# A change to a kernel

A Trainium2 kernel in raw Bass. Each change is traced through the code before it is run; then its result is given, and at the end why.

## The inputs

The reference program's inputs, by name, type and shape:

~~~text
L0_attn_hidden_states: float32 [2, 1024, 256]
L0_attn_Wq: float32 [256, 256]
L0_attn_Wk: float32 [256, 256]
L0_attn_Wv: float32 [256, 256]
L0_attn_Wo: float32 [256, 256]
L0_attn_splat_positions: float32 [16, 8, 16]
L0_attn_splat_directions: float32 [16, 8, 16]
L0_attn_splat_log_scales: float32 [16, 8]
L0_attn_splat_log_amplitudes: float32 [16, 8]
L0_attn_directional_strength: float32 []
L0_attn_position_sensitivity: float32 []
L0_attn_gsa_strength: float32 []
L0_ffn_gate_w: float32 [256, 768]
L0_ffn_up_w: float32 [256, 768]
L0_ffn_down_w: float32 [768, 256]
L0_ffn_gate_scale: float32 [768]
L0_ffn_up_scale: float32 [768]
L0_ffn_down_scale: float32 [256]
L1_attn_memory: float32 [256, 128]
L1_attn_Wq: float32 [1024, 256]
L1_attn_Wk: float32 [1024, 128]
L1_attn_Wv: float32 [1024, 128]
L1_attn_Wo: float32 [256, 1024]
L1_attn_log_beta: float32 [8]
L1_attn_g_state: float32 [256]
L1_attn_b_state: float32 [256]
L1_attn_g_mem: float32 [128]
L1_attn_b_mem: float32 [128]
L1_ffn_ln1_w: float32 [256]
L1_ffn_ln2_w: float32 [256]
L1_ffn_kv_d_w: float32 [256, 64]
L1_ffn_q_d_w: float32 [256, 64]
L1_ffn_k_u_w: float32 [64, 128]
L1_ffn_v_u_w: float32 [64, 256]
L1_ffn_q_u_w: float32 [64, 128]
L1_ffn_rope_k_w: float32 [256, 128]
L1_ffn_rope_q_w: float32 [64, 128]
L1_ffn_o_w: float32 [256, 256]
L1_ffn_sh_gate: float32 [256, 128]
L1_ffn_sh_up: float32 [256, 128]
L1_ffn_sh_down: float32 [128, 256]
L1_ffn_r_gate: float32 [7, 256, 128]
L1_ffn_r_up: float32 [7, 256, 128]
L1_ffn_r_down: float32 [7, 128, 256]
L1_ffn_router_w: float32 [256, 7]
L1_ffn_router_b: float32 [7]
~~~

## The kernel

This version passes the check below. Parts that the changes do not touch are left out, as marked.

~~~python
from collections import deque
from contextlib import ExitStack, contextmanager
from itertools import islice
import numpy as np
import concourse.bass as bass
from concourse import mybir
F32 = mybir.dt.float32
F32R = mybir.dt.float32r
BF16 = mybir.dt.bfloat16
U32 = mybir.dt.uint32
ALU = mybir.AluOpType
ACT = mybir.ActivationFunctionType
X_AXIS = mybir.AxisListType.X
P = 128
B, S, D = 2, 1024, 256
# ... lines 16 to 23 left out
HH, NM = 8, 256
MC = NM // P
NE, NR = 8, 7
EPS = 1e-5
# ... lines 28 to 34 stand in the diff
    def __init__(self, nc, ctx, ins, out):
        self.nc, self.ctx, self.ins, self.out = nc, ctx, ins, out
        self.scopes = [ctx]
# ... lines 38 to 60 left out
    def ps(self, name, shape, dt=F32):
        self.n += 1
        n = int(np.prod(shape[1:]))
        t = self.scopes[-1].enter_context(self.nc.psum_tensor(f"{name}_{self.n}", [P, -(-n // 512) * 512], dt))
        dims = "abcd"[:len(shape) - 1]
        return t[:, 0:n].rearrange(f"p ({' '.join(dims)}) -> p {' '.join(dims)}",
                                   **dict(zip(dims, shape[1:]))) if len(dims) > 1 else t[:, 0:n]
# ... lines 68 to 92 left out
def products(e, out, pairs):
    last = None
    for n, (lhsT, rhs) in enumerate(pairs):
        last = e.matmul(out, lhsT, rhs, start=n == 0, stop=n == len(pairs) - 1)
# ... lines 97 to 99 left out
class Constants(Stage):
    def __init__(self, k):
        self.k = k
        k.ident = k.sb("ident", [P, P])
# ... lines 104 to 106 left out
        self.made = k.sem("constants")
    def pool(self, e):
        k, step = self.k, Steps(self.made)
# ... lines 110 to 113 left out
        e.wait_ge(self.made, step.n)
        def keep(t, compare, base, pattern, by_row, fill):
            step(e.affine_select(out=t, in_=t, compare_op=compare, fill=fill, base=base, pattern=pattern,
                                 channel_multiplier=by_row))
            e.wait_ge(self.made, step.n)
        keep(k.ident[:], ALU.not_equal, 0, [[-1, P]], 1, 1.0)
        for half in (0, HALF):
# ... lines 121 to 127 left out
        for half in (0, HALF):
            keep(k.mask_by[:, 1], ALU.not_equal, half + HALF - 1, [[0, 2], [0, HALF]], -1, BIG)
class Moments:
# ... lines 131 to 133 left out
        self.mean, self.var, self.half = k.sb("mean", [P, n]), k.sb("var", [P, n]), k.sb("half", [P, n])
# ... lines 135 to 137 left out
    def finish(self, e, step, done, count=1):
        st, mean, var, half = self.st, self.mean, self.var, self.half
        e.wait_ge(step.sem, step.n)
        step(e.tensor_tensor(mean[:], st[:, :, 1], st[:, :, 4], ALU.add))
        step(e.tensor_tensor(half[:], st[:, :, 1], st[:, :, 4], ALU.subtract))
        step(e.tensor_tensor(var[:], st[:, :, 2], st[:, :, 5], ALU.add))
        e.wait_ge(step.sem, step.n)
        step(e.tensor_scalar(mean[:], mean[:], 0.5, None, ALU.mult))
        step(e.tensor_tensor(half[:], half[:], half[:], ALU.mult))
        e.wait_ge(step.sem, step.n)
        step(e.tensor_scalar(half[:], half[:], 0.25, None, ALU.mult))
        e.wait_ge(step.sem, step.n)
        e.scalar_tensor_tensor(var[:], var[:], 1.0 / self.d, half[:], ALU.mult, ALU.add).then_inc(done, 1)
        e.wait_ge(done, count)
def half_root(k, e, var):
    return e.activation(var[:], var[:], ACT.Sqrt, bias=k.eps[:])
class FirstNorm(Stage):
# ... lines 155 to 160 left out
            self.xn = [k.sb("xn", [P, D]) for _ in range(2)]
            self.pt = [k.ps("pt", [P, DC, P]) for _ in range(2)]
# ... lines 163 to 180 left out
    def pe(self, e):
        k = self.k
        e.wait_ge(self.wvl_made, 1)
        for t in range(NT + 1):
            p = t % 2
            if t < NT:
# ... lines 187 to 189 left out
                for c in range(DC):
                    turn = e.transpose(self.pt[p][:, c, :], self.xn[p][:, c * P:(c + 1) * P], k.ident[:])
# ... lines 192 to 217 left out
        k, step = self.k, Steps(self.steps)
# ... lines 219 to 249 left out
        self.pos, self.dirs, self.half = (k.sb(n, [P, DC, P]) for n in ("pos", "dirs", "half"))
# ... lines 251 to 352 left out
        b, step = self.b, Steps(self.b_steps)
# ... lines 354 to 364 left out
        q, step = self.cols, Steps(self.steps)
# ... lines 366 to 429 left out
        self.gs, self.us, self.dsc = k.sb("gs", [P, FC]), k.sb("us", [P, FC]), k.sb("dsc", [P, D])
# ... lines 431 to 438 left out
        for _ in islice(self.left, count):
            pass
    def operations(self, e):
        unit, step = self.unit, Steps(self.steps)
# ... lines 443 to 468 left out
class SwiGLU(Stage):
# ... lines 470 to 476 left out
            self.py = [k.ps("py", [P, D]) for _ in range(2)]
# ... lines 478 to 481 left out
        self.gate_in, self.up_in, self.silu_made, self.fused, self.fh_made, self.fl_made, self.down_in, self.scaled, self.added = k.sems(
            "gate_in up_in silu_made fused fh_made fl_made down_in scaled added")
# ... lines 484 to 525 left out
    def dve(self, e):
        k, w = self.k, self.w
        for m in range(NB * FC + 1):
# ... lines 529 to 537 left out
            if m:
# ... lines 539 to 541 left out
                e.tensor_tensor(self.fl[(m - 1) % self.SLOTS][:], self.fz[(m - 1) % 3][:],
                                f32(self.fh[(m - 1) % self.SLOTS][:]), ALU.subtract).then_inc(self.fl_made, 1)
# ... lines 544 to 548 left out
    def scale(self, e, n):
        b = n % 2
        e.wait_ge(self.down_in, n + 1)
        if n >= 2:
            e.wait_ge(self.added, n - 1)
        e.tensor_tensor(self.y[b][:], self.py[b][:], self.w.dsc[:], ALU.mult).then_inc(self.scaled, 1)
    def pool(self, e):
        k = self.k
        for n in range(NT):
# ... lines 558 to 560 left out
            e.tensor_tensor(k.x[:, n, :], k.x[:, n, :], self.y[n % 2][:], ALU.add).then_inc(self.added, 1)
# ... lines 562 to 565 left out
        for part in self.parts:
            part.pe(e)
    def act(self, e):
        for part in self.parts:
            part.act(e)
    def dve(self, e):
        for part in self.parts:
            part.dve(e)
    def pool(self, e):
        for part in self.parts:
            part.pool(e)
    def sp(self, e):
        for part in self.parts:
# ... lines 579 to 582 left out
class AttentionOperands:
    def __init__(self, k, kinds, scope, early):
        self.early = early
# ... lines 586 to 592 left out
        self.qs = [k.sb_right(scope, "queries", [P, 2, S], F32R) for _ in range(early)]
# ... lines 594 to 596 left out
        for _ in range(self.early, 3):
# ... lines 598 to 606 left out
    def load(self, k, e, g):
        p = g % 3
        for w, (_, tile, at, first) in enumerate(self.of):
            u, q, keys = self.head(g, w), self.qs[p][:, tile, :], self.ks[p][:, tile, :]
            for t, r, src, n in ((q, 0, k.rec_q, 32), (q, 32, k.rec_q, 16), (keys, 0, k.rec_k, 16), (keys, 16, k.rec_k, 32)):
                e.dma_start(f32(t[at + r:at + r + n, :]), src[u, first:first + n, :]).then_inc(self.loaded[p], 16)
class AttentionStart(Stage):
    def __init__(self, k, t, records):
        self.k, self.t, self.records = k, t, records
        self.made = k.sem("made")
    def clear(self, e):
# ... lines 618 to 629 stand in the diff
        operands.others(k)
        self.negmax = [k.sb("negmax", [P, 2, 4, QT]) for _ in range(2)]
        self.rows = [k.sb("rows", [4 * QT, P], F32R) for _ in range(2)]
        self.probs = [k.sb("probs", [P, 4, block_width(*block)]) for block in BLOCKS]
        self.weighed = [k.sb("weighed", [P, 512]) for _ in range(2)]
        self.rec = [k.sb("rec", [P, 4, 4]) for _ in range(2)]
        self.tmp = [k.sb("tmp", [P, 4, 4, HD]) for _ in range(2 if operands.nk == 2 else 0)]
        self.px = [k.ps("px", [P, 2, 512]) for _ in range(2)]
# ... lines 638 to 644 stand in the diff
        self.k, self.ops, self.t, self.records = k, operands, t, records
        self.order = self.ORDERS[operands.nk]
        self.vals, self.heads = k.vals, k.heads
# ... lines 648 to 650 left out
        self.place_made = k.sem("place_made")
# ... lines 652 to 667 left out
        return max(n for n, (_, block) in enumerate(self.steps) if block == i)
# ... lines 669 to 673 left out
    def schedule(self):
# ... lines 675 to 678 left out
        for g in range(groups):
            ahead = self.maxima(g + 1) if g + 1 < groups else iter(())
            values += [(g, i) for i in range(n)]
            scores, halves = iter(self.steps), {"d": [(g - 1, 1), (g, 0)], "t": [(g - 1, 1), (g, 0)]}
            for later in range(g + 2 if g else self.ops.early, min(g + 3, groups)):
                yield "load", later, None, None
            for what in self.order if g else self.first():
# ... lines 686 to 695 left out
                elif what in "dt":
                    of, half = halves[what].pop(0)
                    if of >= 0:
                        yield "drain" if what == "d" else "turn", of, None, half
# ... lines 700 to 702 left out
        yield "drain", groups - 1, None, 1
        yield "turn", groups - 1, None, 1
    def first(self):
        order = self.order
        for _ in range(order[:order.index("d")].count("v")):
# ... lines 708 to 710 left out
        out, scores, late = "", 0, 0
        for what in order:
# ... lines 713 to 715 left out
            if what == "r":
                out += "m" * late
                late = 0
            out += what
            if what == "s":
                scores += 1
                if scores >= 16 and late:
                    out += "m"
                    late -= 1
        return out
    def width(self, i):
        half, j = self.blocks[i]
        return block_width(half, j), j >= 4 * half
    def sp(self, e):
        k, tl, t = self.k, self.ops, self.t
# ... lines 731 to 737 stand in the diff
                    self.records.wait_stored(e)
                tl.load(k, e, g)
            elif what == "rows":
                e.wait_ge(self.x_read, self.places(g, "rows", None))
                rows = f32(tl.qs[g % 3][STACK:STACK + HALF + 1:HALF, :, :]).rearrange("r w (t q) -> r (w t) q", t=QT)
                e.dma_start(rows, f32(t.rows[g % 2][:])).then_inc(self.row_sent, 16)
        for p in range(3):
            e.wait_ge(self.loaded[p], 16 * tl.PARTS * len(range(p, tl.groups, 3)))
        e.wait_ge(self.row_sent, 16 * tl.groups)
    def places(self, g, what, arg):
        at = self.units.index((what, g, None, arg))
# ... lines 749 to 755 stand in the diff
            if what in ("max", "rows", "turn"):
                places += 1
            if what == "max":
                width, parts = arg
                diag = [t * P + P == c + width for t, c in parts][0]
                if g > maxed:
                    e.wait_ge(self.loaded[p], 16 * ops.PARTS * (g // 3 + 1))
                    maxed = g
# ... lines 764 to 769 stand in the diff
                            at = HALF * n
                            to = px[:, n, 0:len(parts) * width].rearrange("p (s k) -> p s k", k=width)
                            e.matmul(to[:, :, width - P + HALF * side:width - HALF + HALF * side],
                                     k.mask_of[at:at + HALF, side, :], k.mask_by[at:at + HALF, side, 0:len(parts), :],
                                     start=side == 0, stop=False, skip_group_check=True)
                for s, (t, c) in enumerate(parts):
                    for n in range(2):
                        _, tile, at, _ = ops.of[w + n]
                        x = e.matmul(px[:, n, s * width:(s + 1) * width], ops.qs[p][at:at + STACK, tile, t * P:(t + 1) * P],
# ... lines 779 to 781 left out
            elif what == "rows":
                e.wait_ge(self.max_whole, g + 1)
                e.wait_ge(self.x_read, places - 1)
                e.matmul(px[0:4 * QT, 0, 0:P], tl.negmax[g % 2][:, 0].rearrange("p w t -> p (w t)"), k.ident[:],
                         start=True, stop=True).then_inc(self.x_in, 1)
            elif what == "scores":
                _, tile, at, _ = ops.of[w]
# ... lines 789 to 793 left out
                if scores >= 3:
                    e.wait_ge(self.exp_made, scores - 2)
                fresh = not ops.adds(w)
                e.matmul(tl.pss[scores % 3][:, 512 - width:512], ops.ks[p][at:at + STACK + 1, tile, j * P:(j + 1) * P],
                         ops.qs[p][at:at + STACK + 1, tile, q1 - width:q1], start=fresh, stop=True,
                         skip_group_check=not fresh).then_inc(self.scored, 1)
                scores += 1
            elif what == "values":
                half, j = self.blocks[arg]
                width, diag = self.width(arg)
                e.wait_ge(self.exp_made, 48 * g + self.last_step(arg) + 1)
                if diag:
                    e.wait_ge(self.cut, self.cuts(g, arg))
# ... lines 807 to 813 left out
            elif what == "turn":
                e.wait_ge(self.po_read, 2 * g + arg + 1)
                e.wait_ge(self.x_read, places - 2)
# ... lines 817 to 821 left out
    def act(self, e):
        tl, n = self.t, len(self.blocks)
        scores = 0
        for what, g, w, arg in self.units:
            if what == "scores":
                width, _ = self.width(arg)
                e.wait_ge(self.scored, scores + 1)
                if g:
                    e.wait_ge(self.summed, n * (g - 1) + arg + 1)
# ... lines 831 to 833 left out
            elif what == "drain":
                e.wait_ge(self.summed, n * g + 4 * (2 * arg + 1))
                if g:
                    e.wait_ge(self.x_in, self.places(g - 1, "turn", arg))
                e.activation(tl.weighed[arg][:], tl.po[:], ACT.Copy).then_inc(self.po_read, 1)
    def dve(self, e):
        tl = self.t
        places, turns, rec, most_steps = 0, 0, Steps(self.rec_steps), Steps(self.max_steps)
        for what, g, w, arg in self.units:
# ... lines 843 to 845 left out
            if what == "max":
# ... lines 847 to 849 left out
                e.wait_ge(self.x_in, places)
# ... lines 851 to 858 left out
            elif what == "rows":
                most = tl.negmax[g % 2]
                e.wait_ge(self.x_read, places - 1)
                least = e.tensor_tensor(most[:, 0, :, 4:QT], most[:, 0, :, 4:QT], most[:, 1, :, 0:4], ALU.min)
                if self.ops.nk == 2:
                    most_steps(least)
                    e.wait_ge(self.max_steps, most_steps.n)
                    e.tensor_tensor(most[:, 0, 3::-2, :], most[:, 0, 3::-2, :], most[:, 0, 0:3:2, :],
                                    ALU.subtract).then_inc(self.max_whole, 1)
                else:
                    least.then_inc(self.max_whole, 1)
                e.wait_ge(self.x_in, places)
                if g >= 2:
                    e.wait_ge(self.row_sent, 16 * (g - 1))
                e.tensor_copy(tl.rows[g % 2][:], px[0:4 * QT, 0, 0:P]).then_inc(self.x_read, 1)
            elif what == "turn":
                e.wait_ge(self.x_in, places)
# ... lines 876 to 878 left out
                part = tl.rec[turns % 2]
# ... lines 880 to 885 left out
                else:
                    if turns == 0:
                        self.records.wait_stored(e)
                    out = self.heads[:, 4 * g:4 * g + 4, 4 * arg:4 * arg + 4, :].rearrange("p w t d -> p t w d")
                e.tensor_tensor(out, ov[:, :, :, 0:HD], part[:].unsqueeze(3).to_broadcast([P, 4, 4, HD]),
                                ALU.mult).then_inc(self.x_read, 1)
                turns += 1
    def pool(self, e):
# ... lines 894 to 899 stand in the diff
            if what == "scores":
                width, diag = self.width(arg)
                if diag and steps % 48 == self.last_step(arg):
                    block = tl.probs[arg][:, :, 0:P]
# ... lines 904 to 907 left out
            elif what == "turn":
                if self.ops.nk == 2:
                    e.wait_ge(self.x_read, self.places(g, "turn", arg))
                    tmp = tl.tmp[turns % 2]
                    out = self.heads[:, 2 * g:2 * g + 2, 4 * arg:4 * arg + 4, :].rearrange("p w t d -> p t w d")
                    e.tensor_tensor(out, tmp[:, :, 0:2, :], tmp[:, :, 2:4, :], ALU.add).then_inc(self.head_out, 1)
                turns += 1
class OutputAndMemory(Stage):
# ... lines 916 to 932 left out
                self.py = [k.ps("py", [P, 2, D]) for _ in range(3)]
# ... lines 934 to 947 left out
    def pe(self, e):
        k = self.k
        def turn(t):
            e.wait_ge(self.o_made, t + 1)
            if t >= 3:
                e.wait_ge(self.added, t - 2)
            for c in range(DC):
                x = e.transpose(self.py[t % 3][:, 0, c * P:(c + 1) * P], self.o[t % 4][:, c * P:(c + 1) * P], k.ident[:])
            x.then_inc(self.turned, 1)
# ... lines 957 to 964 left out
        for t in range(NT):
# ... lines 966 to 968 left out
            products(e, self.py[t % 3][:, 1], [(self.ot[t % 4][:, c, :], self.w[:, c, :])
                                               for c in range(DC)]).then_inc(self.y_in, 1)
# ... lines 971 to 976 left out
        e.wait_ge(self.added, NT)
# ... lines 978 to 1024 left out
    def dve(self, e):
        k = self.k
        mem, of_x, of_h = Steps(self.mem_steps), Steps(self.x_steps), Steps(self.h_steps)
        for t in range(NT):
# ... lines 1029 to 1032 left out
            if t == 14:
# ... lines 1034 to 1038 left out
                for m in range(MC):
                    e.tensor_scalar(self.mn[:, m, :], self.mem[:, m, :], self.mm.mean[:, m:m + 1], self.mm.var[:, m:m + 1],
                                    ALU.subtract, ALU.mult).then_inc(self.mem_normed, 1)
            e.wait_ge(self.y_in, t + 1)
            e.tensor_tensor(k.x[:, t, :], k.x[:, t, :], self.py[t % 3][:, 1], ALU.add).then_inc(self.added, 1)
            if t:
                e.wait_ge(self.added, t)
                self.mx.start(e, k.x, of_x, [t - 1])
        e.wait_ge(self.mem_turned, 1)
        e.tensor_scalar(self.mt[:], self.pa[0][0][:, 0], self.gm[:], self.bm[:], ALU.mult, ALU.add).then_inc(self.mt_made, 1)
        e.wait_ge(self.added, NT)
# ... lines 1050 to 1061 left out
        for h in range(HH):
            for t in (2 * h, 2 * h + 1):
                e.tensor_scalar(k.h[:, t, :], k.x[:, t, :], self.mx.mean[:, t:t + 1], self.mx.var[:, t:t + 1],
                                ALU.subtract, ALU.mult).then_inc(self.h_made, 1)
            e.wait_ge(self.folded, h + 1)
            e.tensor_copy(k.to_out[:, h], self.pa[h % 2][2][:]).then_inc(self.c_out, 1)
# ... lines 1068 to 1077 left out
        e.tensor_tensor(k.rms[:], mean[:], var[:], ALU.add).then_inc(self.h_squares, 1)
        for n, root in enumerate((k.hop_scale, k.rms)):
            e.wait_ge(self.h_roots, n + 1)
            of_h(e.reciprocal(root[:], root[:]))
    def pool(self, e):
        for t in range(NT):
            if t >= 4:
                e.wait_ge(self.turned, t - 3)
            e.tensor_copy(self.o[t % 4][:].rearrange("p (h d) -> p h d", h=H),
# ... lines 1087 to 1093 stand in the diff
        self.n = self.CHAINS * self.GROUPS * self.STEPS
        chains = range(self.CHAINS)
        with k.scope():
            self.gs, self.bs = k.sb("gs", [P, DC]), k.sb("bs", [P, DC])
            self.carry, self.share, self.spread = k.sb("carry", [P, 128]), k.sb("share", [P, 8]), k.sb("spread", [P, 8])
            self.xn = [k.sb("xn", [P, D]) for _ in range(2)]
            self.xt = [k.sb("xt", [P, 2, DC, P]) for _ in chains]
            self.sw = [k.sb("sw", [P, 2, HH, NM]) for _ in range(self.CHAINS + 1)]
            self.ra, self.rp = [k.sb("ra", [P, NM, 2]) for _ in range(7)], [k.sb("rp", [P, NM, 2]) for _ in range(6)]
            self.top = [k.sb("top", [P, 16, 8]) for _ in chains]
            self.sums = k.sb("sums", [P, 16, 8])
            self.st = [[k.sb("st", [P, self.PAIRS, 6]) for _ in range(2)] for _ in chains]
            self.z = [[k.sb("z", [P, 16]) for _ in range(2)] for _ in chains]
            self.neg, self.tau, self.m2, self.root, self.rec, self.step, self.inv, self.w, self.y = (
# ... lines 1108 to 1114 stand in the diff
            "loaded consts tau_made xn_made state_in xt_made scored s_made top_made ra_made rp_made ra_read rp_read cut_made "
            "turned wt_made y_in y_out math")
        self.neg_made, self.asked, self.root_made = ([k.sem(n) for _ in chains] for n in "neg_made asked root_made".split())
        self.move_made = [k.sem("move_made") for _ in chains]
        self.summed, self.spread_made, self.pool_steps = k.sems("summed spread_made pool_steps")
    def tile(self, g, i):
        return 2 * (g % 4 + 4 * (g // 12)) + i
    def rounds(self, beat):
        return [(beat - 1 - r, r) for r in (2, 1, 0) if 0 <= beat - 1 - r < self.n]
    def ends(self, g):
        return 0 <= g < self.n and g // 4 % 3 == 2
    def begins(self, g):
# ... lines 1127 to 1132 stand in the diff
        return self.sw[g % 5][:, i, h, c * P:(c + 1) * P]
    def sp(self, e):
        e.dma_start(self.gs[:], self.k.ins["g_state"]).then_inc(self.loaded, 16)
        e.dma_start(self.bs[:], self.k.ins["b_state"]).then_inc(self.loaded, 16)
        e.wait_ge(self.loaded, 32)
    def pe(self, e):
        e.drain()
        k = self.k
        def turn(g, q):
            n = 8 * g + q
            e.wait_ge(self.cut_made, n + 1)
            if n >= 2:
                e.wait_ge(self.wt_made, n - 1)
            for h in range(2):
                for c in range(2):
                    x = e.transpose(self.pt[n % 2][:, 2 * h + c, :], self.view(g, q)[:, h, c * P:(c + 1) * P], k.ident[:])
            x.then_inc(self.turned, 1)
        def scores(g, i, half):
            n, step = 4 * g + 2 * i + half, g // 4 % 3
            if n >= 2:
                e.wait_ge(self.s_made, n - 1)
            if step:
                e.wait_ge(self.wt_made, 8 * (g - 4) + 4 * i + 2 * half + 2)
            else:
                e.wait_ge(self.xt_made, 2 * (g % 4 + 4 * (g // 12)) + i + 1)
            rhs = k.again if step else k.to_scores
            for h in range(4):
                for c in range(2):
# ... lines 1161 to 1206 stand in the diff
        def relus(g, r, q, n):
            c = g % 4
            e.wait_ge(self.neg_made[c], 4 * (g // 4) + r + 1)
            if n >= 7:
                e.wait_ge(self.ra_read, n - 6)
            for h in range(2):
                x = e.activation(self.ra[n % 7][:, :, h], self.view(g, q)[:, h, :], ACT.Relu,
                                 bias=self.neg[c][:, 2 * q + h:2 * q + h + 1])
            x.then_inc(self.ra_made, 1)
        def root(g, r):
            c = g % 4
            e.wait_ge(self.asked[c], 3 * (g // 4) + r + 1)
            e.activation(self.root[c][:], self.z[c][0][:] if r == 0 else self.y[c][:], ACT.Sqrt).then_inc(self.root_made[c], 1)
        def square(g, q):
            n = 8 * g + q
            e.wait_ge(self.turned, n + 1)
            e.activation(self.view(g, q).rearrange("p h n -> p (h n)"), self.pt[n % 2][:].rearrange("p a t -> p (a t)"),
                         ACT.Square).then_inc(self.wt_made, 1)
        def scores(g, i, half):
            n = 4 * g + 2 * i + half
            e.wait_ge(self.scored, n + 1)
            if self.ends(g - 5):
                e.wait_ge(self.y_in, self.tile(g - 5, i) + 1)
# ... lines 1230 to 1236 left out
            x.then_inc(self.cut_made, 1)
        for beat in self.beats():
            rounds = {r: g for g, r in self.rounds(beat)}
# ... lines 1240 to 1249 stand in the diff
            for q in range(self.BY_ACT):
                if 1 in rounds:
                    relus(rounds[1], 1, q, ra)
                    ra += 1
            if w is not None:
                scores(w, 0, 1)
            for q in range(self.BY_ACT):
# ... lines 1257 to 1264 stand in the diff
                if 2 in rounds and q < self.PAIRS:
                    cut(rounds[2], q)
                if 2 in rounds and q >= 2:
                    square(rounds[2], q - 2)
                if q == 4:
                    if w is not None:
# ... lines 1271 to 1276 stand in the diff
        e.memset(self.carry[:], 1.0).then_inc(self.consts, 1)
        for n in range(8):
            e.memset(self.share[:, n:n + 1], -1.0 / (n + 1)).then_inc(self.consts, 1)
# ... lines 1280 to 1283 left out
        def state(g):
            for i in range(2):
# ... lines 1286 to 1288 left out
                e.tensor_scalar(self.xn[n % 2][:], k.h[:, n, :], k.hop_mean[:, n:n + 1], k.hop_scale[:, n:n + 1],
                                ALU.subtract, ALU.mult).then_inc(self.xn_made, 1)
        def most(g, r):
# ... lines 1292 to 1294 left out
            e.tensor_scalar(self.tau[c][:], self.neg[c][:], -1.0, 0.0, ALU.mult, ALU.add).then_inc(self.tau_made, 1)
# ... lines 1296 to 1308 left out
        def spread(g):
# ... lines 1310 to 1313 left out
            e.tensor_tensor(self.sums[:], self.sums[:], self.spread[:].unsqueeze(1).to_broadcast([P, 16, 8]),
                            ALU.add).then_inc(self.spread_made, 1)
        state(0)
        for beat in self.beats():
            rounds = {r: g for g, r in self.rounds(beat)}
# ... lines 1319 to 1327 left out
    def start(self, e, g):
        e.wait_ge(self.top_made, 16 * (g + 1))
        e.tensor_tensor_scan(self.sums[:].rearrange("p h n -> p (h n)"), self.carry[:],
                             self.top[g % 4][:].rearrange("p h n -> p (h n)"), 0.0, ALU.mult,
                             ALU.add).then_inc(self.summed, 1)
# ... lines 1333 to 1335 left out
    def newton(self, e, g, r, step, read_a, read_p):
# ... lines 1337 to 1340 left out
        neg, m2, root, rec, move, inv, w, y = (t[c][:] for t in (
# ... lines 1342 to 1345 left out
        step(e.tensor_tensor(by_pool, by_pool, neg[:, 2 * self.BY_ACT:], ALU.add))
        at = step.n
        yield
        e.wait_ge(self.math, at)
        step(e.tensor_tensor(m2, m, m, ALU.mult))
        at = step.n
        yield
        e.wait_ge(self.math, at)
# ... lines 1354 to 1366 stand in the diff
            at = step.n
            step(e.scalar_tensor_tensor(w, m, 2.0, m_old, ALU.mult, ALU.add))
            e.wait_ge(self.move_made[c], 2 * (g // 4) + r)
            step(e.reciprocal(inv, move))
            at_inv = step.n
            yield
            e.wait_ge(self.math, at)
            step(e.tensor_tensor(y, z_old, z, ALU.subtract))
            at = step.n
            yield
            e.wait_ge(self.math, at)
            e.wait_ge(self.math, at_inv)
            step(e.tensor_tensor(y, y, inv, ALU.mult))
            at = step.n
            yield
            e.wait_ge(self.math, at)
            step(e.scalar_tensor_tensor(y, w, -2.0 / 3.0, y, ALU.mult, ALU.add))
            at = step.n
            yield
            e.wait_ge(self.math, at)
            step(e.scalar_tensor_tensor(y, z, -1.0, y, ALU.add, ALU.mult))
            at = step.n
            yield
            e.wait_ge(self.math, at)
            step(e.tensor_tensor(y, y, inv, ALU.mult))
            at = step.n
            yield
            e.wait_ge(self.math, at)
            step(e.scalar_tensor_tensor(y, y, -3.0, m2, ALU.mult, ALU.add))
            at = step.n
            yield
            e.wait_ge(self.math, at)
            e.tensor_scalar(y, y, 0.0, None, ALU.max).then_inc(self.asked[c], 1)
            yield
            e.wait_ge(self.root_made[c], 3 * (g // 4) + r + 1)
            step(e.tensor_tensor(rec, root, m, ALU.add))
            at = step.n
            yield
            e.wait_ge(self.math, at)
            step(e.reciprocal(rec, rec))
            at = step.n
            yield
            e.wait_ge(self.math, at)
            step(e.scalar_tensor_tensor(move, z, -1.0, rec, ALU.add, ALU.mult))
        at = step.n
        yield
        e.wait_ge(self.math, at)
        x = e.scalar_tensor_tensor(neg, move, -1.0 / NM, neg, ALU.mult, ALU.add)
        x.then_inc(self.neg_made[c], 1)
    def dve(self, e):
        e.drain()
        k = self.k
        step = Steps(self.math)
        self.bn_a, self.bn_p = 0, 0
        e.wait_ge(self.loaded, 32)
        e.wait_ge(self.consts, 18)
        def finish(ops):
            for _ in ops:
                pass
        def moments(g, r, between):
            st = self.st[g % 4][r % 2]
            pool, act = range(self.BY_ACT, self.PAIRS), range(self.BY_ACT)
            for q in [*pool, *act] if r == 2 else [*act, *pool]:
                if q < self.BY_ACT:
                    e.wait_ge(self.ra_made, self.bn_a + 1)
                    e.bn_stats(st[:, q, :], self.ra[self.bn_a % 7][:].rearrange("p n h -> p (n h)")).then_inc(self.ra_read, 1)
                    self.bn_a += 1
                else:
                    e.wait_ge(self.rp_made, self.bn_p + 1)
# ... lines 1436 to 1461 stand in the diff
        for beat in self.beats():
            rounds = {r: g for g, r in self.rounds(beat)}
            w = beat if beat < self.n else None
# ... lines 1465 to 1495 stand in the diff
    PARTS = ((0, 0), (1, 0), (0, 1), (1, 1))
    stores_go_on = True
    def __init__(self, k, operands, place):
# ... lines 1499 to 1508 left out
            self.xn = [k.sb("xn", [P, D]) for _ in range(8)]
# ... lines 1510 to 1512 left out
            self.pt = [k.ps("pt", [P, DC, P]) for _ in range(2)]
# ... lines 1514 to 1524 left out
        self.th, self.tl = parts[:4], parts[4:]
    def sp(self, e):
        k, ops = self.k, self.operands
        e.dma_start(self.ln1[:], k.ins["ln1_w"]).then_inc(self.ln_loaded, 16)
        for n, src, _ in self.names:
# ... lines 1530 to 1532 left out
        for i in range(NB):
            for n, (s, c) in enumerate(self.PARTS):
                scratch, h0 = (k.rec_q, k.rec_k)[s], (i // 2) * H + c * 8
                e.wait_ge(self.tl_made, 4 * i + n + 1)
                for r, t in ((0, self.th), (HD, self.tl)):
                    e.dma_start(scratch[h0:h0 + 8, r:r + HD, (i % 2) * 512:(i % 2) * 512 + 512],
                                f32(t[n])).then_inc(self.sent[n], 16)
# ... lines 1540 to 1546 stand in the diff
            e.wait_ge(self.sent[n], 32 * NB)
    def pe(self, e):
        k, hi, lo = self.k, self.hi, self.lo
        def turn(t):
            if t % 8 < 4 and t < 4:
                e.wait_ge(self.xn_by_dve, t + 1)
            else:
                e.wait_ge(self.xn_by_act, t - 3)
            if t >= 2:
                e.wait_ge(self.xl_made, DC * (t - 1))
            for c in range(DC):
                x = e.transpose(self.pt[t % 2][:, c, :], self.xn[t % 8][:, c * P:(c + 1) * P], k.ident[:])
            x.then_inc(self.turned, 1)
# ... lines 1560 to 1570 left out
        def part(i, n):
# ... lines 1572 to 1612 left out
    def act(self, e):
# ... lines 1614 to 1622 left out
        def norm(t):
            if t >= 8:
                e.wait_ge(self.turned, t - 7)
            e.activation(self.xn[t % 8][:], k.h[:, t, :], ACT.Copy, scale=k.rms[:, t:t + 1]).then_inc(self.xn_by_act, 1)
# ... lines 1627 to 1637 left out
        def part(i, n):
# ... lines 1639 to 1651 left out
        for n, _, _ in self.names[1:]:
# ... lines 1653 to 1677 left out
    def dve(self, e):
        k = self.k
        def low(t):
            i, ts = t // 4, slice(t % 4 * P, (t % 4 + 1) * P)
            e.wait_ge(self.xh_made, DC * (t + 1))
            for c in range(DC):
                e.scalar_tensor_tensor(self.xl[i % 2][:, c, ts], self.pt[t % 2][:, c, :], self.ln1[:, c:c + 1],
                                       f32(self.xh[i % 2][:, c, ts]), ALU.mult, ALU.subtract).then_inc(self.xl_made, 1)
        def latents(i):
            e.wait_ge(self.dh_made, i + 1)
            e.tensor_tensor(self.dl[i % 2][:], self.pd[:], f32(self.dh[i % 2][:]), ALU.subtract).then_inc(self.dl_made, 1)
# ... lines 1689 to 1697 left out
        def rest(i, n):
            m = 4 * i + n
            e.wait_ge(self.th_made, m + 1)
            e.scalar_tensor_tensor(self.tl[n], self.ta[m % 2][:], 1.0 if self.PARTS[n][0] else HD ** -0.5,
                                   f32(self.th[n]), ALU.mult, ALU.subtract).then_inc(self.tl_made, 1)
        for t in range(4):
            e.tensor_scalar(self.xn[t][:], k.h[:, t, :], k.rms[:, t:t + 1], None, ALU.mult).then_inc(self.xn_by_dve, 1)
# ... lines 1705 to 1707 left out
        for m, (n, _, _) in enumerate(self.names):
            e.wait_ge(self.hi_made, m + 1)
            e.tensor_tensor(self.lo[n][:], self.raw[n][:], f32(self.hi[n][:]), ALU.subtract).then_inc(self.lo_made, 1)
# ... lines 1711 to 1732 left out
        rest(NB - 1, 3)
    def pool(self, e):
        ops = self.operands
# ... lines 1736 to 1741 stand in the diff
            e.wait_ge(self.tb_made, m + 1)
            e.tensor_tensor(self.ta[m % 2][:], self.ta[m % 2][:], self.tb[m % 2][:], ALU.add).then_inc(self.summed, 1)
class OutputAndExperts(Stage):
    TURN, LOGITS = 9, 11
    def __init__(self, k):
# ... lines 1747 to 1758 left out
            self.xn = [k.sb("xn", [P, D]) for _ in range(8)]
# ... lines 1760 to 1769 left out
                self.pt = [k.ps("pt", [P, DC, P]) for _ in range(2)]
                self.pl = [k.ps("pl", [P, 64]) for _ in range(2)]
            self.pg, self.pu = [k.ps("pg", [P, 512]) for _ in range(2)], [k.ps("pu", [P, 512]) for _ in range(2)]
            self.py = [k.ps("py", [P, D]) for _ in range(4)]
        (self.wo_loaded, self.small_loaded, self.loaded, self.dw_loaded, self.o_made, self.o_turned, self.ot_made,
# ... lines 1775 to 1777 left out
         self.y_in, self.y_read) = k.sems(
# ... lines 1779 to 1791 left out
    def pe(self, e):
        k = self.k
        def turn(t):
            e.wait_ge(self.o_made, t + 1)
            if t >= 4:
                e.wait_ge(self.added, t - 3)
            for c in range(DC):
                x = e.transpose(self.po[t % 4][:, 0, c * P:(c + 1) * P], self.o[t][:, c * P:(c + 1) * P], k.ident[:])
            x.then_inc(self.o_turned, 1)
# ... lines 1801 to 1929 left out
        k, step, stats = self.k, Steps(self.steps), Steps(self.stats)
# ... lines 1931 to 2025 left out
def stages(k):
    first = k.used()
# ... lines 2028 to 2032 left out
    k.h, half = place[:, 0:NT * D].rearrange("p (t d) -> p t d", t=NT), place[:, NT * D:]
    k.hop_mean, k.hop_scale, k.rms = k.sb("hop_mean", [P, NT]), k.sb("hop_scale", [P, NT]), k.sb("rms", [P, NT])
    out = [Constants(k)]
    with ExitStack() as kept:
        with k.scope():
# ... lines 2038 to 2055 left out
            last = OutputAndMemory(k)
# ... lines 2057 to 2071 left out
def two_layer_kernel(nc, ins, out):
    with ExitStack() as ctx:
        k = Kernel(nc, ctx, ins, out)
        todo = stages(k)
# ... lines 2076 to 2187 left out
~~~

## The check

Each version is built for the chip and then run in the instruction-level simulator with its race detector on. The run must end, and the outputs must be finite and agree with the reference within bounds. A version can fail by a data race, a semaphore race, a deadlock, NaN or inf, wrong values, a read of memory that it has not written, or a refusal by the build. The simulator fills memory that was never written with NaN and refuses most reads of bytes that still belong to an earlier tile. The race detector takes semaphore waits and drains, with what follows from them, as order. Queue order serves between TensorE's matmuls and transposes, except in the row-tile case below; on another engine it does not order a compute instruction's write after an earlier compute instruction's read, whatever the distance. It also counts as data races, when nothing orders them, two engines on one PSUM bank and 32-partition quadrant, reads included; two matmuls from different row tiles of one tiling mode into one bank and quadrant; and two Pool instructions in which different Q7 cores both read or both write the same 16 partitions, the cores being counted from each operand's start partition. A wait on an engine's compute instruction covers its earlier compute instructions. Most reads of SBUF or PSUM bytes last written under another tensor's name are refused, padding included.

## Change 1, to the kernel above

~~~diff
--- before.py
+++ after.py
@@ -28,7 +28,7 @@
 BIG = -3.0e38
 REC = 64
 HALF = P // 2
-STACK = 48
+STACK = HALF - 1
 def f32(x):
     return x.bitcast(F32)
 class Kernel:
@@ -618,12 +618,13 @@
         t = self.t
         self.records.wait_stored(e)
         for p in range(t.early):
+            e.memset(f32(t.qs[p][:]), 0.0).then_inc(self.made, 1)
             e.memset(f32(t.ks[p][:]), 1.0).then_inc(self.made, 1)
     def sp(self, e):
         t = self.t
         self.records.wait_stored(e)
         for p in range(t.early):
-            e.wait_ge(self.made, p + 1)
+            e.wait_ge(self.made, 2 * (p + 1))
             t.load(self.k, e, p)
 class AttentionTiles:
     def __init__(self, k, operands):
@@ -638,7 +639,7 @@
         self.pss = [k.ps("pss", [P, 512]) for _ in range(3)]
         self.po = k.ps("po", [P, 512])
 class Attention(Stage):
-    ORDERS = {1: "msmssmsvsmsmssvvdsmsmssssmsssmsmssvsmmssvsmssvmssdvsmsmvsssmvssmsmvsmssvsssvrtssstsss", 2: "mmsssmsmmsssvvmssmsssmsssmsdsmssvmsssmvmssvvdmssmsvsmssvssmstsstsmssmssvmsssvvrssvsss"}
+    ORDERS = {1: "mmsssvmssmsvmsssmvsmsssmsssdmssstsmssmvmsssmvsmsvvdssmsmvsssmvmsssmvssmsvsssrtsssvsss", 2: "mmssvmsmssvmssmsvsmsssmsmsssvsmdsssmvsmssmvsmssvsmsvsmssdmsmssvmsssmvsssvrsssttsssvss"}
     CHUNKS = ((P, ((0, 0), (4, 512))), (2 * P, ((1, 0), (5, 512))), (3 * P, ((2, 0),)), (3 * P, ((6, 512),)),
               (512, ((3, 0),)), (512, ((7, 512),)), (512, ((4, 0),)), (512, ((5, 0),)), (512, ((6, 0),)), (512, ((7, 0),)))
     def __init__(self, k, operands, t, records):
@@ -731,7 +732,7 @@
         for what, g, _, _ in self.units:
             if what == "load":
                 if g < 3:
-                    e.wait_ge(self.place_made, g + 1 - tl.early)
+                    e.wait_ge(self.place_made, 2 * (g + 1 - tl.early))
                 else:
                     e.wait_ge(self.scored, 48 * (g - 2))
                 if g == tl.groups // B:
@@ -749,7 +750,7 @@
         return sum(u[0] in ("max", "rows", "turn") for u in self.units[:at + 1])
     def pe(self, e):
         k, tl, ops = self.k, self.t, self.ops
-        places, scores, maxed = 0, 0, -1
+        places, scores, maxed, std_place = 0, 0, -1, {}
         for what, g, w, arg in self.units:
             p = g % 3
             px = tl.px[places % 2]
@@ -764,6 +765,10 @@
                 if places > 2:
                     e.wait_ge(self.x_read, places - 2)
                 fresh = not ops.adds(w)
+                if fresh:
+                    std_place[arg] = places
+                else:
+                    assert places == std_place[arg] + 2
                 if diag and fresh:
                     for side in range(2):
                         for n in range(2):
@@ -894,6 +899,7 @@
         tl, n = self.t, len(self.blocks)
         turns = 0
         for p in range(self.ops.early, 3):
+            e.memset(f32(self.ops.qs[p][:]), 0.0).then_inc(self.place_made, 1)
             e.memset(f32(self.ops.ks[p][:]), 1.0).then_inc(self.place_made, 1)
         steps = 0
         for what, g, w, arg in self.units:
@@ -1087,7 +1093,8 @@
                           self.heads[:, t // QT * H:(t // QT + 1) * H, t % QT, :]).then_inc(self.o_made, 1)
 class Hopfield(Stage):
     CHAINS, GROUPS, STEPS, ROUNDS = 4, 2, 3, 3
-    BY_ACT = 4
+    BY_ACT = 3
+    RESULTS = (((0, 0, 0, 1, 1, 1, 1, 1, 1, 1, 1), (4, 1, 1, 1, 1, 1, 1, 1, 1, 0, 0), (4, 1, 1, 1, 1, 1, 1, 1, 1, 0, 0), (4, 1, 1, 1, 1, 1, 1, 1, 1, 0, 0), (4, 1, 1, 1, 1, 1, 1, 1, 1, 0, 0), (8,)), ((0,), (16,), (16,), (16, 0, 0, 2, 2, 2, 2, 2, 2, 2, 2)))
     PAIRS = 8
     def __init__(self, k):
         self.k = k
@@ -1108,7 +1115,7 @@
                 [k.sb(n, [P, 16]) for _ in chains] for n in "neg tau m2 root rec step inv w y".split())
             self.pss = [k.ps("pss", [P, 4, NM]) for _ in range(2)]
             self.pt = [k.ps("pt", [P, 4, P]) for _ in range(2)]
-            self.pz = [k.ps("pz", [P, D]) for _ in range(2)]
+            self.pz = [k.ps("pz", [P, 2, D]) for _ in range(2)]
         (self.loaded, self.consts, self.tau_made, self.xn_made, self.state_in, self.xt_made, self.scored, self.s_made, self.top_made,
          self.ra_made, self.rp_made, self.ra_read, self.rp_read, self.cut_made, self.turned, self.wt_made,
          self.y_in, self.y_out, self.math) = k.sems(
@@ -1127,6 +1134,21 @@
         return g < self.n and g // 4 % 3 == 0
     def beats(self):
         return range(self.n + self.CHAINS)
+    def added(self, beat):
+        early, late = {12: [(8, 0)], 13: [(8, 1)], 14: [(9, 0), (9, 1)], 15: [(10, 0)], 16: [(10, 1), (11, 0)], 25: [(20, 1)], 26: [(21, 1)]}, {16: [(11, 1)], 24: [(20, 0)], 25: [(21, 0)], 26: [(22, 0), (22, 1)], 27: [(23, 0)]}
+        return early.get(beat, ()), late.get(beat, ())
+    def results(self, beat):
+        before, among = [], [[] for _ in range(self.PAIRS + 2)]
+        for last, table in zip((self.n // 2, self.n), self.RESULTS):
+            first = last - self.CHAINS
+            todo = [(g, i, h) for g in range(first, last) for i in range(2) for h in range(HH)]
+            if 0 <= beat - first - 3 < len(table):
+                at = sum(map(sum, table[:beat - first - 3]))
+                counts = table[beat - first - 3]
+                before, at = todo[at:at + counts[0]], at + counts[0]
+                for q, count in enumerate(counts[1:]):
+                    among[q], at = todo[at:at + count], at + count
+        return before, among
     def view(self, g, q):
         return self.sw[g % 5][:, q // 4, 2 * (q % 4):2 * (q % 4) + 2, :]
     def turned_view(self, g, i, h, c):
@@ -1161,46 +1183,44 @@
                     lhsT = self.turned_view(g - 4, i, 4 * half + h, c) if step else self.xt[g % 4][:, i, c, :]
                     x = e.matmul(self.pss[n % 2][:, h, :], lhsT, rhs[:, 4 * half + h, c, :], start=c == 0, stop=c == 1)
             x.then_inc(self.scored, 1)
-        def result(g, i):
+        def result(g, i, h):
             n = self.tile(g, i)
-            state = max(m for m in range(min(g + 6, self.n)) if self.begins(m))
-            e.wait_ge(self.wt_made, 8 * g + 4 * i + 4)
-            e.wait_ge(self.xt_made, self.tile(state, i) + 1)
-            if n >= 2:
+            e.wait_ge(self.wt_made, 8 * g + 4 * i + h // 2 + 1)
+            if h == 0 and n >= 2:
                 e.wait_ge(self.y_out, n - 1)
-            for h in range(HH):
-                for c in range(2):
-                    x = e.matmul(self.pz[i][:], self.turned_view(g, i, h, c), k.to_out[:, h, c, :],
-                                 start=(h, c) == (0, 0), stop=(h, c) == (HH - 1, 1))
-            x.then_inc(self.y_in, 1)
+            for c in range(2):
+                x = e.matmul(self.pz[i][:, 1, :], self.turned_view(g, i, h, c), k.to_out[:, h, c, :],
+                             start=(h, c) == (0, 0), stop=(h, c) == (HH - 1, 1))
+            if h == HH - 1:
+                x.then_inc(self.y_in, 1)
         def state(g, i):
             n = self.tile(g, i)
             e.wait_ge(self.xn_made, n + 1)
             if n >= 2:
                 e.wait_ge(self.xt_made, n - 1)
-            if self.ends(g - 6):
-                e.wait_ge(self.y_out, self.tile(g - 6, i) + 1)
             for c in range(DC):
-                x = e.transpose(self.pz[i][:, c * P:(c + 1) * P], self.xn[n % 2][:, c * P:(c + 1) * P], k.ident[:])
+                x = e.transpose(self.pz[i][:, 0, c * P:(c + 1) * P], self.xn[n % 2][:, c * P:(c + 1) * P], k.ident[:])
             x.then_inc(self.state_in, 1)
         for i in range(2):
             state(0, i)
         for beat in self.beats():
+            before, among = self.results(beat)
             if beat < self.n:
                 scores(beat, 0, 0)
                 scores(beat, 0, 1)
             if self.begins(beat + 1):
                 for i in range(2):
                     state(beat + 1, i)
+            for part in before:
+                result(*part)
             if beat < self.n:
                 scores(beat, 1, 0)
                 scores(beat, 1, 1)
-            for i in range(2):
-                if self.ends(beat - 4):
-                    result(beat - 4, i)
-                if 0 <= beat - 3 < self.n:
-                    for q in range(4 * i, 4 * i + 4):
-                        turn(beat - 3, q)
+            for q in range(self.PAIRS + 2):
+                if q < self.PAIRS and 0 <= beat - 3 < self.n:
+                    turn(beat - 3, q)
+                for part in among[q]:
+                    result(*part)
     def act(self, e):
         e.drain()
         ra = 0
@@ -1240,10 +1260,10 @@
             last = {r: g for g, r in self.rounds(beat - 1)}
             w = beat if beat < self.n else None
             for q in range(self.BY_ACT):
-                if 2 in rounds:
+                if 2 in rounds and beat <= self.n:
                     relus(rounds[2], 2, q, ra)
                     ra += 1
-                if q == 1 and 0 in last:
+                if q == 1 and 0 in last and beat <= self.n:
                     root(last[0], 0)
             if w is not None:
                 scores(w, 0, 0)
@@ -1257,8 +1277,8 @@
                 if 0 in rounds:
                     relus(rounds[0], 0, q, ra)
                     ra += 1
-            if 2 in rounds:
-                root(rounds[2], 2)
+                if q == 1 and 2 in rounds:
+                    root(rounds[2], 2)
             if w is not None:
                 scores(w, 1, 0)
             for q in range(self.PAIRS + 2):
@@ -1271,6 +1291,13 @@
                         scores(w, 1, 1)
                     if 1 in rounds:
                         root(rounds[1], 1)
+                if q == 6 and beat >= self.n:
+                    for n in range(self.BY_ACT):
+                        if 1 in rounds:
+                            relus(rounds[1], 2, n, ra)
+                            ra += 1
+                    if 0 in rounds:
+                        root(rounds[0], 0)
     def pool(self, e):
         e.drain()
         k = self.k
@@ -1354,13 +1381,15 @@
         x = e.scalar_tensor_tensor(z, m2, 256.0, st[:, :, 2], ALU.mult, ALU.add)
         if r == 0:
             x.then_inc(self.asked[c], 1)
+            yield
             step(e.reciprocal(rec, m))
+            for _ in range(8):
+                yield
+            e.wait_ge(self.root_made[c], 3 * (g // 4) + 1)
+            step(e.tensor_tensor(root, z, root, ALU.subtract))
             at = step.n
             yield
-            e.wait_ge(self.root_made[c], 3 * (g // 4) + 1)
-            step(e.tensor_tensor(root, z, root, ALU.subtract))
-            yield
-            e.wait_ge(self.math, step.n)
+            e.wait_ge(self.math, at)
             step(e.tensor_tensor(move, root, rec, ALU.mult))
         else:
             step(x)
@@ -1436,26 +1465,27 @@
                     e.bn_stats(st[:, q, :], self.rp[self.bn_p % 6][:].rearrange("p n h -> p (n h)")).then_inc(self.rp_read, 1)
                     self.bn_p += 1
                 next(between, None)
-                next(between, None)
-            finish(between)
-        def largest(g, i, half):
+                if g + r + 1 >= self.n:
+                    next(between, None)
+        def largest(g, i, half, between):
             n = 4 * g + 2 * i + half
             e.wait_ge(self.s_made, n + 1)
             for h in range(4 * half, 4 * half + 4):
                 e.max(self.top[g % 4][:, 8 * i + h, :], self.sw[g % 5][:, i, h, :]).then_inc(self.top_made, 1)
+                next(between, None)
         def state(g, i):
             n = self.tile(g, i)
             e.wait_ge(self.state_in, n + 1)
             if g >= 12:
                 e.wait_ge(self.scored, 4 * (g - 11))
             for c in range(DC):
-                x = e.tensor_scalar(self.xt[g % 4][:, i, c, :], self.pz[i][:, c * P:(c + 1) * P], self.gs[:, c:c + 1],
+                x = e.tensor_scalar(self.xt[g % 4][:, i, c, :], self.pz[i][:, 0, c * P:(c + 1) * P], self.gs[:, c:c + 1],
                                     self.bs[:, c:c + 1], ALU.mult, ALU.add)
             x.then_inc(self.xt_made, 1)
         def result(g, i):
             n = self.tile(g, i)
             e.wait_ge(self.y_in, n + 1)
-            e.tensor_tensor(k.x[:, n, :], k.x[:, n, :], self.pz[i][:], ALU.add).then_inc(self.y_out, 1)
+            e.tensor_tensor(k.x[:, n, :], k.x[:, n, :], self.pz[i][:, 1, :], ALU.add).then_inc(self.y_out, 1)
         for i in range(2):
             state(0, i)
         late = iter(())
@@ -1465,31 +1495,31 @@
             if 2 in rounds:
                 moments(rounds[2], 2, late)
             finish(late)
+            after = self.newton(e, rounds[2], 2, step, self.bn_a, self.bn_p) if 2 in rounds else iter(())
             if 1 <= beat <= self.n:
                 self.least(e, beat - 1)
-            if self.ends(beat - 5):
-                result(beat - 5, 1)
+            for tile in self.added(beat)[0]:
+                result(*tile)
             if w is not None:
-                largest(w, 0, 0)
-            after = self.newton(e, rounds[2], 2, step, self.bn_a, self.bn_p) if 2 in rounds else iter(())
+                largest(w, 0, 0, after)
             if 1 in rounds:
                 moments(rounds[1], 1, after)
             finish(after)
+            after = self.newton(e, rounds[1], 1, step, self.bn_a, self.bn_p) if 1 in rounds else iter(())
             if self.begins(beat + 1):
                 for i in range(2):
                     state(beat + 1, i)
             if w is not None:
-                largest(w, 0, 1)
-            after = self.newton(e, rounds[1], 1, step, self.bn_a, self.bn_p) if 1 in rounds else iter(())
+                largest(w, 0, 1, after)
             if 0 in rounds:
                 moments(rounds[0], 0, after)
             finish(after)
-            if self.ends(beat - 4):
-                result(beat - 4, 0)
+            for tile in self.added(beat)[1]:
+                result(*tile)
             late = self.newton(e, rounds[0], 0, step, self.bn_a, self.bn_p) if 0 in rounds else iter(())
             if w is not None:
-                largest(w, 1, 0)
-                largest(w, 1, 1)
+                largest(w, 1, 0, late)
+                largest(w, 1, 1, late)
                 self.start(e, w)
         result(self.n - 1, 1)
 class LatentProjections(Stage):
@@ -1540,7 +1570,7 @@
             if i == 2:
                 for n in range(4):
                     e.wait_ge(self.sent[n], 64)
-                e.wait_ge(self.cleared, 1)
+                e.wait_ge(self.cleared, 2)
                 ops.load(k, e, 0)
     def wait_stored(self, e):
         for n in range(4):
@@ -1736,6 +1766,7 @@
         e.memset(self.vals[:], 0.0).then_inc(self.vals_clear, 1)
         e.wait_ge(self.vals_clear, 1)
         e.memset(self.vals[:, :, :, HD:HD + 1], 1.0).then_inc(self.vals_clear, 1)
+        e.memset(f32(ops.qs[0][:]), 0.0).then_inc(self.cleared, 1)
         e.memset(f32(ops.ks[0][:]), 1.0).then_inc(self.cleared, 1)
         for m in range(4 * NB):
             e.wait_ge(self.ta_made, m + 1)
~~~

### Trace

1. Hunks in order.
 - `STACK` goes from 48 to 63. This moves the row-maximum row to partitions 63 and 127 and lengthens the contractions to 63 and 64.
 - `AttentionStart.clear`, `Attention.pool` and `LatentProjections.pool` add a zero memset of `qs`. Waits on `made`, `place_made` and `cleared` double.
 - Both `ORDERS` strings are new, and `pe` gains an assert on `std_place`.
 - Hopfield: `BY_ACT` is 3. `RESULTS`, `added` and `results` are new. `pz` becomes `[P, 2, D]`, with states in half 0 and results in half 1.
 - PE `result` is per `h`, and three waits change or go. ACT `relus`/`root` move for beats past `n`. `newton` gains yields. DVE interleaves newton with `largest` and adds results on a table.

2. STACK. Does the score matmul read rows nobody wrote? It reads `at:at+64`. Loads fill rows 0..47 of each half, the `qs` memset gives zeros in 48..62, `ks` holds 1.0 there, and the rows DMA writes `STACK:STACK+HALF+1:HALF` = 63 and 127. Zero times one adds nothing, and the maxima stop at row 62. Reloads of a slot rewrite only rows 0..47. Every row has a writer.

3. Counts. Each `p` increments twice, and the loads wait `2 * (p + 1)`, `2 * (g + 1 - tl.early)` and `2`. Both memsets precede the wait's value. PE reads after `loaded[p]`, whose DMA was issued after that wait. This is consistent.

4. ORDERS. Counting letters, both new strings hold 20 m, 48 s, 12 v, 2 d, 2 t and 1 r (85 in all). String 1 has 3 v before the first d and 4 between the d's; string 2 has 4 and 4. Drain `(g, 0)` needs 4 blocks summed, so that fits. In string 2 both t follow r, hence no turn falls between a group's maxima, which suits `places == std_place[arg] + 2`. The generator `maxima` and the `steps` order are left out, so nothing more can be drawn from them.

5. PSUM space in Hopfield: `pss` 2 x 2 banks, `pt` 2 x 1, `pz` 2 x 512 floats = 2 x 1 bank. That makes 8, as before, since `ps` already padded `pz` to 512. The two halves of `pz[i]` are therefore one 2 KiB bank on the same quadrants.

6. Waits that went with the removed lines:
 - in PE `result`, `e.wait_ge(self.xt_made, self.tile(state, i) + 1)`, which held the matmuls until DVE had read the state out of `pz[i]`;
 - in PE `state`, `e.wait_ge(self.y_out, self.tile(g - 6, i) + 1)`, which held the transposes until DVE had read the result.
 
 Splitting the tile separates columns only. The Trainium skill's PSUM page says TensorE writing and VectorE reading one bank and quadrant at the same time collide even at disjoint columns. Does another line restore the order?

7. Results table by hand. n = 24, so the first table has first = 8 and starts at beat 11.
 - Beat 11: `(0, 0, 0, 1, ...)` issues (8,0,0..7) in `among`.
 - Beat 12: `before` is 4 parts, (8,1,0..3); then (8,1,4..7) and (9,0,0..3).
 - Beat 13: `before` is (9,0,4..7).
 
 The states come from `begins(beat + 1)`: g = 13 at beat 12, g = 14 at beat 13.

8. Beat 12 on PE: `scores(12, 0, 0)`, `scores(12, 0, 1)`, `state(13, 0)`, `state(13, 1)`, then at once `result(8, 1, 0)`. `state(13, 1)` transposes into `pz[1][:, 0]` and increments `state_in`. DVE then runs `e.wait_ge(self.state_in, n + 1)` and two `tensor_scalar` reads of `pz[1][:, 0, ...]`. The result's matmul writes `pz[1][:, 1, :]`. Its waits are `wt_made` at 8*8 + 4 + 0 + 1 = 69, an ACT count from the squares of g = 8, and `y_out` only `if h == 0 and n >= 2`; here n = `tile(8, 1)` = 1, so none. The squares of g = 8 belong to beat 11 and cannot carry an order from DVE's later read. `state(13, 1)` itself waits for `xt_made` n - 1 = 10 with n = 11, which excludes tile 11's own read. Nothing makes PE wait for DVE's read of `pz[1]`.

9. Beat 13 repeats it on `pz[0]`: after `state(14, 0)`, `result(9, 0, 4)` has h nonzero and waits for only `wt_made` 75, while DVE reads `pz[0][:, 0]`. PE's intervening `state(14, 1)` waits for `xt_made` 12, while tile 12's read makes it 13. Also open.

10. The opposite direction: `added` puts (8,1) at DVE beat 13, reading `pz[1][:, 1]`. PE's `state(14, 1)` writes `pz[1][:, 0]` after `xn_made` 14 and `xt_made` 12. The latter is a beat-12 DVE count, before that add. Only Pool could order these, and its `state` placement is left out, so this case remains possible rather than shown.

11. Is the accumulation itself sound? Result (9,0) is open in `pz[0]` after h = 3 when `state(14, 0)` transposes into the same bank. Repeated fp32 transposes into `pt` overwrite, which suggests they begin a group. The skill says a `first_mm` write clears the written bits of the whole bank, so h = 4 with `start=False` would overwrite h = 0..3. On a chip wrong values would follow for that tile, if transposes carry the flag as their use implies.

12. `BY_ACT` = 3: Pool gets 5 pairs and `range` bounds follow it; `root` at q == 1 still occurs. ACT's tail relus for beats 24 and later use `rounds[1]` with r = 2, matching the next beat's `rounds[2]`. The `newton` changes make `at`, now set after the subtraction into `root`, the waited step, and keep the read of `root` ordered.

13. Weighing: step 8 is unordered on every schedule, at beat 12 of the Hopfield stage, between a PE write and DVE reads in one bank and quadrant. The detector counts that as a data race. Step 11's lost sum comes a beat later. The forecast is a data race.

Verdict before the run: it fails with a data race (chance of passing: 4 in 100).

### Result

The version failed with a data race.

~~~text
PsumBankConflict: PSUM bank conflict (core 0): PE WRITE(pz_387) and the earlier DVE READ(pz_387) both use PSUM bank 6, partitions 0-31, and nothing orders them: the earlier instruction is DVE instruction #1629 and engine PE is only synchronized with DVE instructions through #1627.
Prior Instruction I-21574 : DVE TensorScalarPtr out=[dt.float32@xt_304_set+128:[[512, 128], [1, 128]]] in=[dt.float32@pz_387_set+128:[[512, 128], [1, 128]], dt.float32@gs_297_set+1:[[2, 128], [1, 1]], dt.float32@bs_298_set+1:[[2, 128], [1, 1]]] op0=AluOpType.mult reverse0=False op1=AluOpType.add reverse1=False apply_transpose=False is_tensor_scalar_addr=False is_scalar_tensor_tensor=False is_tensor_tensor_scan=False negate_second_output=False  update:S[cut_215]++1
Current Instruction I-6424 :  PE Matmult wait:S[down_in_174]>=65 out=[dt.float32@pz_387_set+256:[[512, 128], [1, 256]]] in=[dt.float32@to_out_222_set:[[4096, 128], [1, 256]], dt.float32@sw_311_set:[[4096, 128], [1, 128]]] start_tensor_calc=True stop_tensor_calc=False tile_size=(128, 128) tile_position=(0, 0) 
~~~

## Trying a fix

Step 8 found this fault. The message shows it one beat earlier: count 65 is `result(8, 0, 0)` at +256, and DVE #1629 reads +128 for `state(12, 0)`, c = 1. PE knows DVE only through #1627. Steps 10 and 11 name sibling faults, mended too.

~~~diff
--- before.py
+++ after.py
@@ -1184,7 +1184,9 @@
                     x = e.matmul(self.pss[n % 2][:, h, :], lhsT, rhs[:, 4 * half + h, c, :], start=c == 0, stop=c == 1)
             x.then_inc(self.scored, 1)
+        read = [0, 0]
         def result(g, i, h):
             n = self.tile(g, i)
             e.wait_ge(self.wt_made, 8 * g + 4 * i + h // 2 + 1)
+            e.wait_ge(self.xt_made, read[i])
             if h == 0 and n >= 2:
                 e.wait_ge(self.y_out, n - 1)
@@ -1199,4 +1201,7 @@
             if n >= 2:
                 e.wait_ge(self.xt_made, n - 1)
+            if g > 12:
+                e.wait_ge(self.y_out, sum(len(self.added(m)[0]) for m in range(g)))
+            read[i] = n + 1
             for c in range(DC):
                 x = e.transpose(self.pz[i][:, 0, c * P:(c + 1) * P], self.xn[n % 2][:, c * P:(c + 1) * P], k.ident[:])
@@ -1209,4 +1214,8 @@
                 scores(beat, 0, 0)
                 scores(beat, 0, 1)
+            if before and before[0][2]:
+                for part in before:
+                    result(*part)
+                before = []
             if self.begins(beat + 1):
                 for i in range(2):
~~~

Results now follow the last state read of their bank. States 13, 14 and 15 wait for 1, 2 and 4 adds, all placed earlier on DVE than the state reads. At beat 13 result (9, 0) closes before `state(14, 0)`. No wait seems to need later PE work, though Pool's order is left out, so a deadlock stays possible, as does a hidden fault in the attention orders or the interleaved newton. Passing is more likely than not. Chance of passing: 77 in 100.

The patched version passed the check.

The pass bears out the three hunks together; none was tested alone, and the patched version was not run on a chip. The patch cures the unordered accesses and keeps the shared tile. PE again waits for DVE at the shared banks, and at beat 13 the states lose their early place. The `y_out` count covers both tiles: `state(14, 0)` waits for 2 adds where `pz[0]` needs 1, so a count per `i` would also do.

## Why change 1 failed

The deciding rule, given by the message and the Trainium skill's PSUM page, is order per bank and quadrant, not per column. Before the change, `e.wait_ge(self.xt_made, self.tile(state, i) + 1)` and the `y_out` wait in `state` supplied it, and one `result` call issued all of a tile's matmuls, so no transpose fell inside an open sum.

A chip could be harmed: the same page gives collisions measured at disjoint columns of one bank, if the accesses overlap in time.

The trace in hindsight. The trace's forecast was right, and steps 6 and 8 reached the cause.

Step 7 is incomplete: "g = 13 at beat 12, g = 14 at beat 13" leaves out g = 15, at beat 14, and, what matters here, g = 12, whose states come at beat 11, where step 7 itself placed (8,0). Step 13's "at beat 12" holds for the pair of step 8 but is not where the run stopped. The pairs of steps 8 and 9 are unordered too, but later, and the failing run did not reach them.

Step 11's lost partial sum stays conditional on the transpose's flag. The patched version avoids it by closing result (9, 0) before `state(14, 0)`, and no run tested that alone. Step 10's direction rests on Pool's left-out `state` lines, and the patched version orders it whatever they hold. The pass shows no fault from the hunks of steps 4 and 12, but not that each reading of left-out lines was right.

To carry over. When a PSUM tile is split by columns and waits are dropped because the halves no longer overlap, check whether both halves still lie in one 2 KiB bank. If they do, keep an order between the two engines' accesses to each quadrant of it, and see that no write that clears the written bits falls inside an open sum there. Start the hand run at the first beat where both users appear.
